# A change to a kernel

A Trainium2 kernel in raw Bass. Each change is traced through the code before it is run; then its result is given, and at the end why.

## The inputs

The reference program's inputs, by name, type and shape:

~~~text
x: float32 [50000, 96]
src: int32 [50000]
dst: int32 [50000]
edge_attr_32: float32 [50000, 32]
L0_gnn_W: float32 [96, 96]
L0_gnn_b: float32 [96]
L1_gnn_W1_msg: float32 [96, 96]
L1_gnn_W1_edge: float32 [32, 96]
L1_gnn_W1_root: float32 [96, 96]
L1_gnn_b1: float32 [96]
L1_gnn_W2_msg: float32 [96, 96]
L1_gnn_W2_edge: float32 [32, 96]
L1_gnn_W2_root: float32 [96, 96]
L1_gnn_b2: float32 [96]
L2_gnn_W: float32 [96, 96]
L2_gnn_b: float32 [96]
L3_gnn_W: float32 [96, 96]
L3_gnn_att_src: float32 [96]
L3_gnn_att_dst: float32 [96]
L3_gnn_bias: float32 [96]
~~~

## The kernel

This version passes the check below. Parts that the changes do not touch are left out, as marked.

~~~python
import numpy as np
import concourse.bass as bass
from concourse import mybir
from contextlib import ExitStack
F32 = mybir.dt.float32
I32 = mybir.dt.int32
F16 = mybir.dt.float16
ALU = mybir.AluOpType
ACT = mybir.ActivationFunctionType
D = 96
DE = 32
Q = 8
# ... lines 13 to 31 left out
LEAK = 0.01
# ... lines 33 to 55 left out
def width(c):
    return STARTS[c + 1] - STARTS[c]
def span(c):
    return slice(STARTS[c], STARTS[c + 1])
def part_of(table, c):
    if c < NL:
        return table[0:EP, :].rearrange("(p k) d -> p k d", p=128)[:, span(c), :]
    return table[EP:TR, :].rearrange("(p k) d -> p k d", k=1)
def sums_of(hist, c):
    return hist.rearrange("(p k) d -> p k d", p=128)[:, span(c), :]
# ... lines 66 to 98 left out
def clear(sp, sems):
# ... lines 100 to 102 left out
    for first, last in zip(firsts, lasts):
        sp.sem_clear(range(first, last + 1))
def turn(pe, psum, tile_of, n, ident):
    for q in range(n):
        last = pe.transpose(psum[0:D, q * 128:(q + 1) * 128], tile_of(q), ident[:, :])
    return last
# ... lines 109 to 120 left out
def norm_stats(dve, tile_of, n, st, mv, u, done):
# ... lines 122 to 124 left out
    for q in range(n):
        last = dve.bn_aggr(mv[:, u, q, :], st[:, q, :])
    last.then_inc(done, 1)
# ... lines 128 to 130 left out
def norm_apply(act, tile_of, out_of, rstd, shift, u, n):
    for q in range(n):
        last = act.activation(out_of(q), tile_of(q), ACT.Identity, bias=shift[:, u, q:q + 1],
                              scale=rstd[:, u, q:q + 1])
    return last
def segment_kernel(nc, x, src_k, dst_ext, dst_before, starts, edge_k, W0, b0, W1m, W1e, W1r, b1, W2m, W2e, W2r, b2,
                   Wg, bg, Wa, att, ba, out):
    ctx = ExitStack()
    with ctx:
# ... lines 140 to 156 left out
        k.before = sb("before", [128, 128])
# ... lines 158 to 168 left out
        k.lastok = sb("lastok", [128, K])
# ... lines 170 to 173 left out
        k.through = sb("through", [D, 128])
# ... lines 175 to 182 left out
        k.O = sb("O", [128, K + 1, D])
# ... lines 184 to 194 left out
def numbering(nc, k, stage, src_k, dst_ext, x, xraw):
    EXACT = 3
    ctx = ExitStack()
    with ctx:
# ... lines 199 to 206 left out
        last = sb("last", [128, K])
# ... lines 208 to 301 left out
        def _(dve):
# ... lines 303 to 308 left out
            dve.tensor_scalar(last[:, :], k.next_same[:, :], -1.0, 1.0, ALU.mult, ALU.add)
            dve.drain()
            dve.tensor_tensor_scan(upto[:, :], last[:, :], last[:, :], 0.0, ALU.add, ALU.max)\
               .then_inc(totals, 1)
            dve.drain()
            dve.tensor_tensor(lasts[:, :], upto[:, :], last[:, :], ALU.subtract)
            dve.tensor_copy(lasti[:, :], last[:, :])
# ... lines 316 to 324 left out
            dve.scalar_tensor_tensor(hi[:, :], hi[:, :], 1.0, last[:, :], ALU.add, ALU.mult)
# ... lines 326 to 410 left out
def entry(nc, k, stage, x, dst_before, starts, xs):
# ... lines 412 to 420 left out
    with ctx:
# ... lines 422 to 440 left out
        after = sb("after", [128, 128])
# ... lines 442 to 451 left out
        spare = k.O[:, HELD_BACK * Q:LATE * Q, :].rearrange("p a b -> p (a b)")
        turned_hi = k.O[:, LATE * Q:K, :].rearrange("p a b -> p (a b)")[:, 0:TILES * 64].bitcast(F16)
        halves = lambda at, n: spare[:, at // 2:(at + n) // 2].bitcast(F16)
        width = 2 * HOT * KP
# ... lines 456 to 462 left out
        psS, psA, psB, psI, psC, psT = ps("psS"), ps("psA"), ps("psB"), ps("psI"), ps("psC"), ps("psT")
# ... lines 464 to 514 left out
        def _(pool):
# ... lines 516 to 519 left out
            for c in range(LATE):
# ... lines 521 to 525 left out
                for q in range(tiles(c)):
                    at = cols(c).start + q
                    pool.indirect_dma_start(k.O[:, at, :], None, x,
# ... lines 529 to 531 left out
        def _(dve):
# ... lines 533 to 559 left out
            dve.tensor_tensor(k.lastok[:, :], t[:, 0:K], k.dead[:, :], ALU.subtract)
# ... lines 561 to 663 left out
        def _(act):
            act.wait_ge(keyed, 1)
            for c in range(NHOT + 1):
# ... lines 667 to 677 left out
                if c < GROUPS:
                    act.wait_ge(src_turned, c + 1)
                    act.activation(turned_hi[:, c * HOT * 128:(c + 1) * HOT * 128], psT[:, :], ACT.Copy)\
# ... lines 681 to 693 left out
        def _(pe):
            for c in range(NHOT + 1):
                u, n = c % 2, hots(c)
                first, final = c == 0, c == NHOT
                if c < NHOT:
                    pe.wait_ge(s_hot, c + 1)
                    if c < GROUPS:
# ... lines 701 to 704 left out
                        for q in range(n):
                            turned = pe.matmul(psT[:, q * 128:(q + 1) * 128], hot_s_hi[:, u, q, :], ident_16[:, :],
# ... lines 707 to 732 left out
def layer0(nc, k, stage, old, x, xraw, xs, hist, t1, r1, W0, b0, Wm, Wr, b):
# ... lines 734 to 736 left out
    with ctx:
# ... lines 738 to 748 left out
        F = sb("F", [128, 1, YW])
        inv = sb("inv", [128, 4, Q])
# ... lines 751 to 758 left out
        N = psN[:, :].rearrange("p (q d) -> p q d", q=Q)
        P = psP[:, :].rearrange("p (b d) -> p b d", b=4)
# ... lines 761 to 823 left out
        def _(pool):
            for c in range(LATE, NCH + 1):
                for q in range(tiles(c)):
                    at = cols(c).start + q
                    pool.indirect_dma_start(k.O[:, at, :], None, x,
# ... lines 829 to 847 left out
        def _(dve):
# ... lines 849 to 851 left out
            def chain(c):
                S = tile(c)
                if c < RAW:
                    dve.wait_ge(raw_in[c % SLOTS], 16 * (c // SLOTS + 1))
                    dve.memset(S[:, :, COUNT:YW], 1.0)
                    dve.tensor_tensor(S[:, :, 0:D], S[:, :, 0:D],
                                      k.raw_factor[:, span(c)].unsqueeze(2).to_broadcast([128, Q, D]), ALU.mult)
                else:
                    dve.wait_ge(gathered.of(c), gathered.by(c))
                    dve.tensor_copy(k.src[:, span(c)], S[:, :, ROW])
# ... lines 862 to 876 left out
            def join(c):
                u, n, v = c % 2, width(c), inv[:, c % 4, 0:width(c)]
                block = STARTS[c] // Q if c < NL else NCH
                if c == NL or STARTS[c] % Q == 0:
# ... lines 881 to 885 left out
                    for q in range(0, tiles(block), 2):
                        a, n2 = cols(block).start + q, min(2, tiles(block) - q)
                        dve.tensor_tensor(k.O[:, a:a + n2, :], k.O[:, a:a + n2, :],
# ... lines 889 to 892 left out
                if c < NL:
                    dve.tensor_tensor(v, v, k.lastok[:, span(c)], ALU.mult)
                    dve.drain()
                dve.wait_ge(mixed, c + 1)
                for q in range(n):
                    at = STARTS[c] + q
                    last = dve.scalar_tensor_tensor(k.O[:, at, :], N[:, q, 0:D], inv[:, c % 4, q:q + 1],
                                                    k.O[:, at, :], ALU.mult, ALU.add)
                last.then_inc(joined, 1)
                dve.drain()
                norm_stats(dve, lambda q: k.O[:, STARTS[c] + q, :], n, st, mv, u, measured)
# ... lines 904 to 925 left out
        def _(act):
            def count(c):
# ... lines 928 to 930 left out
                act.activation(inv[:, c % 4, 0:width(c)], tile(c)[:, :, COUNT], ACT.Sqrt).then_inc(counted, 1)
# ... lines 932 to 935 left out
            def apply(c):
                act.wait_ge(factored, c + 1)
                own = lambda q: k.O[:, STARTS[c] + q, :]
# ... lines 939 to 946 left out
            def take(c):
# ... lines 948 to 951 left out
                if width(c) > 1:
                    to = tr_out[:, u, :, :].rearrange("p (b q) d -> p b (q d)", b=4)
                    for a in range(0, width(c) // 2, 2):
                        z = min(a + 2, width(c) // 2)
                        last = act.activation(to[:, a:z, :], P[:, a:z, 0:4 * D], ACT.Copy)
                    last.then_inc(taken, 1)
# ... lines 958 to 974 left out
        def _(pe):
# ... lines 976 to 985 left out
            def turn_x(c, i):
                pe.wait_ge(normed, c + 1)
                turn_half(c, i, psX, lambda q: k.O[:, STARTS[c] + q, :], copied_x, turned_x)
            def mix(c):
# ... lines 990 to 992 left out
                for q in range(width(c)):
                    last = pe.matmul(N[:, q, 0:D], sT[:, c % 2, q * 128:(q + 1) * 128], w0[:, :], start=True, stop=True)
                last.then_inc(mixed, 1)
            def multiply(c):
# ... lines 997 to 999 left out
                for q in range(width(c)):
                    last = pe.matmul(P[:, q // 2, q % 2 * 2 * D:(q % 2 + 1) * 2 * D],
                                     xT[:, c % 2, q * 128:(q + 1) * 128], w[:, :], start=True, stop=True)
                last.then_inc(multiplied, 1)
# ... lines 1004 to 1017 left out
def layer1(nc, k, stage, old, name, table, root_rows, hist, edge_k, We, to, node):
# ... lines 1019 to 1023 left out
    with ctx:
# ... lines 1025 to 1032 left out
        F = sb("F", [128, 1, D])
        R = sb("R", [128, HELD, Q, D])
# ... lines 1035 to 1037 left out
        if first:
# ... lines 1039 to 1042 left out
            psT, psP = ps("psT", 2), ps("psP", 4)
            P = psP[:, :].rearrange("p (q d) -> p q d", q=Q)
# ... lines 1045 to 1147 left out
        def _(dve):
# ... lines 1149 to 1187 left out
            def join(c):
# ... lines 1189 to 1192 left out
                if c < NL:
                    for q in range(n):
                        at = STARTS[c] + q
                        last = dve.scalar_tensor_tensor(R[:, s, q, :], tile(c)[:, q, :], k.lastok[:, at:at + 1],
                                                        R[:, s, q, :], ALU.mult, ALU.add)
                else:
                    last = dve.tensor_tensor(r, F[:, :, :], r, ALU.add)
                dve.drain()
                if first:
                    for q in range(n):
                        last = dve.scalar_tensor_tensor(r[:, q, :], r[:, q, :], LEAK, r[:, q, :], ALU.mult, ALU.max)
                    last.then_inc(joined, 1)
                else:
                    dve.scalar_tensor_tensor(leaked[:, 0:n, :], r, LEAK, r, ALU.mult, ALU.max).then_inc(joined, 1)
                    dve.drain()
                    dve.tensor_tensor(k.O[:, span(c), :], k.O[:, span(c), :], leaked[:, 0:n, :], ALU.add)
                    dve.drain()
                    norm_stats(dve, lambda q: k.O[:, STARTS[c] + q, :], n, st, mv, c % 2, measured)
# ... lines 1211 to 1238 left out
        def _(act):
# ... lines 1240 to 1242 left out
            def copy(c):
# ... lines 1244 to 1246 left out
                act.activation(xT[0:D, 0:width(c) * 128], psT[0:D, 0:width(c) * 128], ACT.Copy).then_inc(copied, 1)
# ... lines 1248 to 1260 left out
            def apply(c):
                u, n = c % 2, width(c)
                act.wait_ge(factored, c + 1)
                own = lambda q: k.O[:, STARTS[c] + q, :]
# ... lines 1265 to 1268 left out
                act.activation(m[:, 0:n, :], k.O[:, span(c), :], ACT.Relu).then_inc(relued, 1)
# ... lines 1270 to 1281 left out
                    apply(t - 1)
        @block.tensor
        def _(pe):
            pe.wait_ge(weights, 16 * PACK + 48 if first else 16 * PACK)
            pe.wait_ge(ready, 1)
            def edges(c):
                if first:
                    if 1 <= c < NCH:
                        pe.wait_ge(added, c)
                else:
                    if WAYS <= c < NCH:
                        pe.wait_ge(chained, c - WAYS + 1)
                    pe.wait_ge(gathered.of(c), gathered.by(c))
                for a in range(0, width(c), 4):
                    n, at = min(4, width(c) - a), STARTS[c] % Q + a
                    if not first:
                        pe.matmul(V(c)[:, a:a + n, :], k.ident[:, :], tile(c)[:, a:a + n, :], start=True, stop=False,
                                  skip_group_check=True)
                    pe.wait_ge(edge_in[at // 4], 16 * (STARTS[c] // Q + 1))
                    mine = we[:, at % PACK * D:(at % PACK + n) * D].rearrange("p (q d) -> p q d", q=n)
                    pe.matmul(V(c)[:, a:a + n, :], edge[:, at // PACK, :], mine,
                              start=first, stop=True, skip_group_check=not first).then_inc(edged, 1)
            def close():
                pe.wait_ge(chained, NL)
                pe.transpose(psE[0][0:D, 0:128], tile(NL - 1)[:, width(NL - 1) - 1, :], k.ident[:, :]).then_inc(ends_turned, 1)
                pe.wait_ge(ends_chained, 1)
                pe.transpose(psE[0][:, 512:512 + D], chain_out[:, 0:128], k.ident[0:D, 0:D]).then_inc(carried, 1)
            def turn_rows(c):
                pe.wait_ge(joined, c + 1)
                if c >= 1:
                    pe.wait_ge(copied, c)
                turn(pe, psT, lambda q: R[:, c % HELD, q, :], width(c), k.ident).then_inc(turned, 1)
            def multiply(c):
                pe.wait_ge(copied, c + 1)
                if c >= 1:
                    pe.wait_ge(taken_r, c)
                for q in range(width(c)):
                    last = pe.matmul(P[:, q, 0:2 * D], xT[:, q * 128:(q + 1) * 128], w[:, :], start=True, stop=True)
                last.then_inc(multiplied, 1)
            edges(0)
            for t in range(LAST + 1):
                if first and t >= 1:
                    multiply(t - 1)
                for c in entering(t + 1):
                    edges(c)
                if t == NL:
                    close()
                if first and t < NL + 1:
                    turn_rows(t)
def layer2(nc, k, stage, old, table, hist, t4, Wg, bg, Wa, att, ba):
    SLOTS = 3
    W2 = 2 * D
    ctx = ExitStack()
    with ctx:
        def sb(name, shape, dt=F32):
            return ctx.enter_context(nc.sbuf_tensor("l2_" + name, shape, dt))
        def ps(name, banks):
            return ctx.enter_context(nc.psum_tensor("l2_" + name, [128, banks * 512], F32))
        def sem(name):
            return stage.sem("l2_" + name)
        wg = sb("wg", [D + 1, D])
        w4 = sb("w4", [D + 1, D + 2])
        waT = sb("waT", [D, D])
        att_in = sb("att_in", [D, 2])
        G = sb("G", [128, SLOTS, Q, W2])
        F = sb("F", [128, 1, W2])
        inv = sb("inv", [128, 2, Q, D])
        vT = sb("vT", [D + 1, Q * 128])
        xT = sb("xT", [D + 1, Q * 128])
        st = sb("st", [128, Q, 6])
        mv = sb("mv", [128, 2, Q, 2])
        lg = sb("lg", [128, 2, Q])
        rstd = sb("rstd", [128, 2, Q])
        shift = sb("shift", [128, 2, Q])
        t_out = sb("t_out", [128, 2, Q, D + 2])
        carry = sb("carry", [128, W2])
        psT, psX, psN, psP = ps("psT", 2), ps("psX", 2), ps("psN", 2), ps("psP", 2)
        N = psN[:, :].rearrange("p (q d) -> p q d", q=Q)
        W4 = D + 2
        PACK = 5
# ... lines 1362 to 1367 stand in the diff
        ready = sem("ready")
        set_up = sem("set_up")
        widened = sem("widened")
        gathered = Landed(k, "l2", SLOTS)
        kept = [sem(f"kept{s}") for s in range(SLOTS)]
        headed = k.sem("l2_headed")
        chained = sem("chained")
        linked = sem("linked")
        carried = sem("carried")
        copied = sem("copied")
        inverted = sem("inverted")
        joined = sem("joined")
        turned_v = sem("turned_v")
        copied_v = sem("copied_v")
        mixed = sem("mixed")
        added = sem("added")
        measured = sem("measured")
        rooted = sem("rooted")
        factored = sem("factored")
        normed = sem("normed")
        turned_x = sem("turned_x")
        copied_x = sem("copied_x")
        multiplied = sem("multiplied")
        taken = sem("taken")
        taken_own = sem("taken_own")
        stored = [sem(f"stored{u}") for u in range(2)]
        tile = lambda c: place(G, c) if c < NL else F[:, :, :]
        LATE = 0
        LAST = NL + LATE + 5
        block = ctx.enter_context(nc.Block())
        @block.sync
        def _(sp):
            clear(sp, old.sems)
            sp.dma_start(wg[0:D, :], Wg).then_inc(weights, 16)
            sp.dma_start(wg[D:D + 1, :], bg).then_inc(weights, 16)
            sp.dma_start(w4[0:D, 0:D], Wa).then_inc(weights, 16)
            sp.dma_start(att_in[:, :], att).then_inc(weights, 16)
            sp.wait_ge(ready, 1)
            sp.dma_start(w4[D:D + 1, 0:D], ba).then_inc(weights, 16)
            for t in range(LAST + 1):
                if t < NCH - 1:
                    sp.wait_ge(chained, t + 1)
                    sp.dma_start(sums_of(hist, t), tile(t)).then_inc(kept[t % SLOTS], 16)
                for c in due(t - 4, LATE):
                    u, n = c % 2, width(c)
                    sp.wait_ge(taken, c + 1)
                    sp.dma_start(part_of(t4, c), t_out[:, u, 0:n, :]).then_inc(stored[u], 16)
            for u in range(2):
                sp.wait_ge(stored[u], 16 * rounds(NL + 1, u, 2))
        @block.gpsimd
        def _(pool):
            for c in range(NL):
                s = c % SLOTS
                if SLOTS <= c < NCH:
                    pool.wait_ge(joined, c - SLOTS + 1)
                    pool.wait_ge(chained, c - SLOTS + 2)
                    pool.wait_ge(kept[s], 16 * (c // SLOTS))
                for q in range(width(c)):
                    at = STARTS[c] + q
                    pool.indirect_dma_start(tile(c)[:, q, :], None, table,
                                            bass.IndirectOffsetOnAxis(k.src[:, at:at + 1], 0))\
                        .then_inc(gathered.of(c), 16)
            for s in range(SLOTS):
                pool.wait_ge(kept[s], 16 * kept_before(s, SLOTS))
            pool.indirect_dma_start(F[:, 0, :], None, hist, bass.IndirectOffsetOnAxis(k.hrow[:, 0:1], 0))\
                .then_inc(headed, 16)
        @block.vector
        def _(dve):
            dve.memset(w4[D:D + 1, :], 0.0).then_inc(ready, 1)
            dve.memset(vT[D:D + 1, :], 1.0)
            dve.memset(xT[D:D + 1, :], 1.0).then_inc(ready, 1)
            dve.wait_ge(set_up, 1)
            dve.tensor_copy(waT[:, :], psT[0:D, 0:D]).then_inc(widened, 1)
            dve.wait_ge(set_up, 2)
            dve.tensor_copy(w4[0:D, D:D + 2], psX[0:D, 0:2]).then_inc(widened, 1)
            def chain(c):
                S = tile(c)
                dve.wait_ge(gathered.of(c), gathered.by(c))
                dve.drain()
                for q in range(width(c)):
                    at = STARTS[c] + q
                    if at:
                        if q and at > 1:
                            dve.wait_ge(linked, links(c, q - 1))
                        before = S[:, q - 1, :] if q else tile(c - 1)[:, width(c - 1) - 1, :]
                        done = dve.scalar_tensor_tensor(S[:, q, :], before, k.cont[:, at:at + 1], S[:, q, :],
                                                        ALU.mult, ALU.add)
                        done.then_inc(linked if q < width(c) - 1 else chained, 1)
            def close():
                dve.wait_ge(carried, 1)
                dve.tensor_copy(carry[:, :], sums).then_inc(copied, 1)
                dve.wait_ge(headed, 16)
# ... lines 1460 to 1479 stand in the diff
                dve.wait_ge(mixed, c + 1)
                dve.tensor_tensor(k.O[:, span(c), :], k.O[:, span(c), :], N[:, 0:n, 0:D], ALU.add).then_inc(added, 1)
            def measure(c):
                u, n = c % 2, width(c)
                dve.drain()
                norm_stats(dve, lambda q: k.O[:, STARTS[c] + q, :], n, st, mv, u, measured)
            def factors(c):
                dve.wait_ge(rooted, c + 1)
                norm_shift(dve, mv, rstd, shift, c % 2, width(c), factored)
            def take_own(c):
                dve.wait_ge(taken, c + 1)
                dve.tensor_copy(k.own[:, span(c), :], t_out[:, c % 2, 0:width(c), D:D + 2]).then_inc(taken_own, 1)
            for t in range(LAST + 1):
                for c in due(t - 1, LATE):
                    divide(c)
                for c in due(t - 3, LATE):
                    factors(c)
                for c in due(t - 1, LATE):
                    join(c)
                for c in due(t - 5, LATE):
                    take_own(c)
                for c in due(t - 2, LATE):
                    add(c)
                if t == NCH + 1:
                    close()
                for c in entering(t):
                    chain(c)
                for c in due(t - 2, LATE):
                    measure(c)
# ... lines 1509 to 1519 stand in the diff
            def copy_v(c):
                act.wait_ge(turned_v, c + 1)
                if c >= 1:
                    act.wait_ge(mixed, c)
                act.activation(vT[0:D, 0:width(c) * 128], psT[0:D, 0:width(c) * 128], ACT.Copy).then_inc(copied_v, 1)
            def root(c):
                u, n = c % 2, width(c)
                act.wait_ge(measured, c + 1)
                act.activation(lg[:, u, 0:n], mv[:, u, 0:n, 1], ACT.Ln, bias=k.eps[:, :])
                act.drain()
                act.activation(rstd[:, u, 0:n], lg[:, u, 0:n], ACT.Exp, scale=-0.5).then_inc(rooted, 1)
            def apply(c):
                act.wait_ge(factored, c + 1)
                own = lambda q: k.O[:, STARTS[c] + q, :]
                norm_apply(act, own, own, rstd, shift, c % 2, width(c)).then_inc(normed, 1)
            def copy_x(c):
                act.wait_ge(turned_x, c + 1)
                if c >= 1:
                    act.wait_ge(multiplied, c)
                act.activation(xT[0:D, 0:width(c) * 128], psX[0:D, 0:width(c) * 128], ACT.Copy).then_inc(copied_x, 1)
            def take(c):
                u, n = c % 2, width(c)
                act.wait_ge(multiplied, c + 1)
                if c >= 2:
                    act.wait_ge(stored[u], 16 * (c // 2))
                    act.wait_ge(taken_own, c - 1)
                for a, z, P in parts(n):
                    last = act.activation(t_out[:, u, a:z, :], P[:, 0:z - a, :], ACT.Copy)
                last.then_inc(taken, 1)
            act.preload_act_table_set("natural_log_exp_and_others")
            act.wait_ge(ready, 2)
            for t in range(LAST + 1):
                for c in due(t - 3, LATE):
                    apply(c)
                for c in due(t - 4, LATE):
                    take(c)
                for c in due(t - 1, LATE):
                    copy_v(c)
                for c in due(t - 3, LATE):
                    copy_x(c)
                for c in due(t, LATE):
                    invert(c)
                for c in due(t - 2, LATE):
                    root(c)
        @block.tensor
        def _(pe):
            pe.wait_ge(weights, 80)
            pe.wait_ge(ready, 2)
            pe.transpose(psT[0:D, 0:D], w4[0:D, 0:D], k.ident[0:D, 0:D]).then_inc(set_up, 1)
            pe.wait_ge(widened, 1)
            pe.matmul(psX[0:D, 0:2], waT[:, :], att_in[:, :], start=True, stop=True).then_inc(set_up, 1)
            pe.wait_ge(widened, 2)
            def turn_v(c):
                pe.wait_ge(joined, c + 1)
                if c >= 1:
                    pe.wait_ge(copied_v, c)
                turn(pe, psT, lambda q: inv[:, c % 2, q, :], width(c), k.ident).then_inc(turned_v, 1)
            def mix(c):
                pe.wait_ge(copied_v, c + 1)
                if c >= 1:
                    pe.wait_ge(added, c)
                for q in range(width(c)):
                    last = pe.matmul(N[:, q, 0:D], vT[:, q * 128:(q + 1) * 128], wg[:, :], start=True, stop=True)
                last.then_inc(mixed, 1)
            def turn_x(c):
                pe.wait_ge(normed, c + 1)
                if c >= 1:
                    pe.wait_ge(copied_x, c)
                turn(pe, psX, lambda q: k.O[:, STARTS[c] + q, :], width(c), k.ident).then_inc(turned_x, 1)
            def multiply(c):
                pe.wait_ge(copied_x, c + 1)
                if c >= 1:
                    pe.wait_ge(taken, c)
                for a, z, P in parts(width(c)):
                    for q in range(a, z):
                        last = pe.matmul(P[:, q - a, :], xT[:, q * 128:(q + 1) * 128], w4[:, :],
                                         start=True, stop=True)
                last.then_inc(multiplied, 1)
            for t in range(LAST + 1):
                for c in due(t - 4, LATE):
# ... lines 1600 to 1610 left out
def layer3(nc, k, stage, t4, hist, out):
# ... lines 1612 to 1615 left out
    with ctx:
# ... lines 1617 to 1623 left out
        F = sb("F", [128, 1, YW])
# ... lines 1625 to 1651 left out
        psB = ctx.enter_context(nc.psum_tensor("l3_psB", [128, 1024], F32))
# ... lines 1653 to 1695 left out
        def _(pool):
# ... lines 1697 to 1712 left out
            def scatter(c):
                u = c % 2
                pool.wait_ge(normed, c + 1)
                for q in range(width(c)):
                    at = STARTS[c] + q
                    pool.indirect_dma_start(out, bass.IndirectOffsetOnAxis(k.nidx[:, at:at + 1], 0),
                                            k.O[:, at, :], None, bounds_check=NP - 1,
# ... lines 1720 to 1730 left out
        def _(dve):
# ... lines 1732 to 1735 left out
            dve.tensor_tensor(to_score[:, :], k.own[:, 0:K, 1], k.lastok[:, :], ALU.mult)
            dve.tensor_scalar(not_last[:, :], k.lastok[:, :], -1.0, BIG, ALU.add, ALU.mult)
# ... lines 1738 to 1747 left out
            def score(c):
# ... lines 1749 to 1754 left out
                dve.tensor_tensor(e[:, 0:n], S[:, :, SCORE], to_score[:, span(c)], ALU.add)
# ... lines 1756 to 1758 left out
                dve.tensor_tensor_scan(now, k.restart[:, span(c)], e[:, 0:n], top[:, at:at + 1], ALU.add, ALU.max)
# ... lines 1760 to 1762 left out
                dve.tensor_tensor(dd[:, u, 2, 0:n], now, not_last[:, span(c)], ALU.add)
# ... lines 1764 to 1766 left out
                dve.tensor_tensor(dd[:, u, 0, 0:n], dd[:, u, 0, 0:n], k.restart[:, span(c)], ALU.add)
                compare(c)
            def compare(c):
                u, n = c % 2, width(c)
                dve.tensor_tensor(mx[:, u, 0:n], dd[:, u, 2, 0:n], own_score[:, span(c)], ALU.max)
                dve.drain()
                dve.tensor_tensor(dd[:, u, 2, 0:n], dd[:, u, 2, 0:n], mx[:, u, 0:n], ALU.subtract)
                dve.tensor_tensor(dd[:, u, 3, 0:n], own_score[:, span(c)], mx[:, u, 0:n], ALU.subtract)\
# ... lines 1775 to 1844 left out
            def measure(c):
                u, n = c % 2, width(c)
                dve.wait_ge(tanhed, c + 1)
                dve.tensor_tensor(e_out[:, c % 3, 0:n, :], tanhs[:, 0:n, :], k.O[:, span(c), :], ALU.add)\
# ... lines 1849 to 1872 left out
        def _(act):
# ... lines 1874 to 1897 left out
            def apply(c):
                u, n = c % 2, width(c)
                act.wait_ge(factored, c + 1)
                norm_apply(act, lambda q: e_out[:, c % 3, q, :], lambda q: k.O[:, STARTS[c] + q, :], rstd, shift, u, n)\
# ... lines 1902 to 1956 left out
~~~

## The check

Each version is built for the chip and then run in the instruction-level simulator with its race detector on. The run must end, and the outputs must be finite and agree with the reference within bounds. A version can fail by a data race, a semaphore race, a deadlock, NaN or inf, wrong values, a read of memory that it has not written, or a refusal by the build. The simulator fills memory that was never written with NaN and refuses most reads of bytes that still belong to an earlier tile. The race detector takes semaphore waits and drains, with what follows from them, as order. Queue order serves between TensorE's matmuls and transposes, except in the row-tile case below; on another engine it does not order a compute instruction's write after an earlier compute instruction's read, whatever the distance. It also counts as data races, when nothing orders them, two engines on one PSUM bank and 32-partition quadrant, reads included; two matmuls from different row tiles of one tiling mode into one bank and quadrant; and two Pool instructions in which different Q7 cores both read or both write the same 16 partitions, the cores being counted from each operand's start partition. A wait on an engine's compute instruction covers its earlier compute instructions. Most reads of SBUF or PSUM bytes last written under another tensor's name are refused, padding included.

## Change 1, to the kernel above

~~~diff
--- before.py
+++ after.py
@@ -1362,6 +1362,7 @@
         P0 = psP[:, 0:PACK * W4].rearrange("p (q d) -> p q d", q=PACK)
         P1 = psP[:, 512:512 + (Q - PACK) * W4].rearrange("p (q d) -> p q d", q=Q - PACK)
         sums = psT[:, 512:512 + W2]
+        shares = psT[:, :].rearrange("p (q d) -> p q d", q=Q)[:, :, 0:D]
         def parts(n):
             return [(0, min(n, PACK), P0)] + ([(PACK, n, P1)] if n > PACK else [])
         weights = sem("weights")
@@ -1460,20 +1461,19 @@
                 select_head(dve, k, F, tile, W2)
                 dve.tensor_tensor(F[:, 0, :], F[:, 0, :], carry[:, :], ALU.add).then_inc(chained, 1)
             def divide(c):
-                v = inv[:, c % 2, 0:width(c), :]
+                v = shares[:, 0:width(c), :]
                 dve.wait_ge(inverted, c + 1)
                 dve.tensor_tensor(v, v, tile(c)[:, :, D:W2], ALU.mult)
             def join(c):
                 u, n = c % 2, width(c)
-                v = inv[:, u, 0:n, :]
                 dve.drain()
                 if c < NL:
                     for q in range(n):
                         at = STARTS[c] + q
-                        last = dve.scalar_tensor_tensor(inv[:, u, q, :], inv[:, u, q, :], k.lastok[:, at:at + 1],
+                        last = dve.scalar_tensor_tensor(inv[:, u, q, :], shares[:, q, :], k.lastok[:, at:at + 1],
                                                         k.O[:, at, :], ALU.mult, ALU.add)
                 else:
-                    last = dve.tensor_tensor(v, v, k.O[:, span(c), :], ALU.add)
+                    last = dve.tensor_tensor(inv[:, u, 0:n, :], shares[:, 0:n, :], k.O[:, span(c), :], ALU.add)
                 last.then_inc(joined, 1)
             def add(c):
                 n = width(c)
@@ -1509,11 +1509,8 @@
         @block.scalar
         def _(act):
             def invert(c):
-                u, n = c % 2, width(c)
-                v = inv[:, u, 0:n, :]
+                v = shares[:, 0:width(c), :]
                 act.wait_ge(chained, c + 1)
-                if c >= 2:
-                    act.wait_ge(turned_v, c - 1)
                 act.activation(v, tile(c)[:, :, 0:D], ACT.Ln)
                 act.drain()
                 act.activation(v, v, ACT.Exp, scale=-1.0).then_inc(inverted, 1)
~~~

### Trace

1. The hunks.
- Hunk 1: new view `shares` of `psT`, shape [128, 8, 96]. With `psT` at [128, 1024] fp32 and `Q = 8`, slot q covers columns q*128 to q*128+95. Slots 0 to 3 lie in bank 0 and slots 4 to 7 in bank 1.
- Hunk 2: `divide` works in place on `shares` (PSUM) instead of `inv[:, c % 2]`. `join` reads `shares` and writes `inv[:, u]`. Semaphores touched: `inverted`, `joined`.
- Hunk 3: `invert` writes `shares` from ScalarE. The wait `act.wait_ge(turned_v, c - 1)` is removed. Semaphores touched: `chained`, `inverted`, `turned_v`.

2. Legality of the new operands. ScalarE writes fp32 to PSUM and reads it back in the `Exp`, with `act.drain()` between. `divide` has one PSUM input (`v`) and one SBUF input. `join` has `shares` as its only PSUM tensor input, while `k.O` and the scalar `k.lastok` are in SBUF. The Trainium skill, "PSUM — Partial Sum Buffer", allows VectorE one tensor input from PSUM and requires 4-byte dtypes for engine writes, and both conditions hold. No allocation is added. The view spans both banks with a step of 128 elements inside the 1024-element row. Nothing here calls for a refusal.

3. First writer under the name. `invert(c)` writes `shares[:, 0:width(c), :]` of tensor `l2_psT` before `divide(c)` reads it, ordered by `dve.wait_ge(inverted, c + 1)`. `inv[:, u, q, :]` is now first written by `join`, and `turn_v` reads it after `pe.wait_ge(joined, c + 1)`. No unwritten bytes are read.

4. All users of `psT` after the change.
- PE setup transpose into `psT[0:D, 0:D]`, and the DVE copy to `waT`.
- PE `turn_v(c)` writes `psT[0:D, q*128:(q+1)*128]` for q below `width(c)`.
- ACT `copy_v(c)` reads `psT[0:D, 0:width(c)*128]`.
- DVE `close` reads `sums = psT[:, 512:704]`.
- New: ACT `invert` writes, DVE `divide` reads and writes, DVE `join` reads.

`shares` has one copy, where `inv` had two by `c % 2`. It overlaps the `turn_v` output on partitions 0 to 95, columns q*128 to q*128+95.

5. Loop order. The definition of `due` is left out. `due(t - j, 0)` is read as chunk t − j where that chunk exists, which fits the waits `c + 1` throughout.
- ACT, trip t: `apply(t-3)`, `take(t-4)`, `copy_v(t-1)`, `copy_x(t-3)`, `invert(t)`, `root(t-2)`.
- DVE, trip t: `divide(t-1)`, `factors(t-3)`, `join(t-1)`, `take_own(t-5)`, `add(t-2)`, `chain` of `entering(t)`, `measure(t-2)`.

6. Trip 0: does `invert(0)` collide with the setup use of bank 0? It waits `chained >= 1`, raised by the last instruction of `chain(0)` on DVE. That instruction follows both setup copies in the DVE stream, and the first copy waited on `set_up >= 1`. A wait on an engine's compute instruction covers its earlier compute instructions, so the transpose and the `waT` copy are ordered before `invert(0)`. Closed by `act.wait_ge(chained, c + 1)`.

7. Chunk 0 through the engines. `invert(0)` raises `inverted` to 1. `divide(0)` waits for it, and `join(0)` begins with `dve.drain()`. The last `join` instruction raises `joined` to 1. `turn_v(0)` waits `joined >= 1`, so PE overwrites `psT` only after every DVE read of `shares` for chunk 0. PE then raises `turned_v` to 1, and `copy_v(0)` waits `turned_v >= 1`. This chain is ordered link by link.

8. Does `invert(c)` overwrite `shares` while DVE still uses it for chunk c − 1, or while PE writes `turn_v(c-1)`? On ACT trip c, `copy_v(c-1)` stands before `invert(c)` and holds `act.wait_ge(turned_v, c)`. That wait follows `turn_v(c-1)`, which followed `joined >= c`. For c = 1: `turned_v >= 1` implies `join(0)` and the transposes are complete. The same holds for c = 5 with `turned_v >= 5`. Both cross-engine pairs are closed.

9. The removed wait. `turned_v >= c - 1` protected `inv[:, u]` against `turn_v(c-2)` still reading it. The writer of `inv[:, u]` is now `join(c)` on DVE. `join(c)` follows `divide(c)`, which waits `inverted >= c + 1`. `invert(c)` came after the wait `turned_v >= c` of step 8, which is stronger than c − 1. For c = 2: `turned_v >= 2` covers `turn_v(0)`, the reader of `inv[:, 0]`. The order carries through, so the removal alone does no harm.

10. Neighbours on ScalarE: `copy_v(c-1)` reads `psT`, and the `Ln` of `invert(c)` writes `psT`. What orders the write after the read? The check states that queue order outside TensorE does not order a write after an earlier read, whatever the distance, so a wait or a drain is needed. Trip 1 by hand:
- `copy_v(0)`: waits `turned_v >= 1`, then `act.activation(vT[0:D, 0:width(c) * 128], psT[0:D, 0:width(c) * 128], ACT.Copy).then_inc(copied_v, 1)`.
- `copy_x(-2)`, `apply(-2)` and `take(-3)` do not exist.
- `invert(1)`: waits `chained >= 2`, then `act.activation(v, tile(c)[:, :, 0:D], ACT.Ln)` into `shares`. The `act.drain()` comes after the `Ln`, not before it.

Both instructions touch partitions 0 to 95, columns 0 to 95, at the least. ACT never waits on `copied_v`.

11. Does `chained >= 2` imply that `copy_v(0)` has finished? The only printed wait on `copied_v` leading back to DVE runs `copy_v(c)`, `mix(c)` (`pe.wait_ge(copied_v, c + 1)`), `add(c)` (`dve.wait_ge(mixed, c + 1)`). `add(0)` stands on DVE trip 2. The definition of `entering` is left out. The dependencies bound it: `divide(1)` opens DVE trip 2 and needs `inverted >= 2`, so `invert(1)` needs `chain(1)` issued on trip 1 or earlier. `chain(1)` therefore precedes `add(0)` in the DVE stream. Before it DVE has waited only on `set_up`, `gathered`, `linked` and `inverted >= 1`. `gathered` for chunks below `SLOTS = 3` comes from Pool DMAs issued with no wait. None of these passes through `copied_v >= 1`. The read in `copy_v(0)` and the write in `invert(1)` are unordered.

12. Middle trip, c = 5. Between `copy_v(4)` and `invert(5)` stands `copy_x(2)`, with waits `turned_x >= 3` and `multiplied >= 2` and no drain. `chain(5)` precedes `add(4)` by the argument of step 11. The position of `mix` in the PE loop is left out, so a transitive order through `turned_x` on later trips cannot be settled. Trip 1 has no `copy_x` and does not depend on it.

13. The end. `close` on DVE trip NCH + 1 reads `sums` in bank 1, which overlaps slots 4 and 5 of `shares`. The PE writer of `sums` is left out, so its order against `invert`, `divide` and `join` of the last chunks is open. This comes after trip 1 in any case.

14. Deadlock. No wait was added and one was removed, and all increments remain. The semaphore counts are unchanged, so no new cycle and no new ambiguous wait arises.

15. Weighing. The operands are legal and the cross-engine pairs on `psT` in steady state are closed by the chain `inverted`, `joined`, `turned_v`. The write-after-read on ScalarE between `copy_v(0)` and the `Ln` of `invert(1)` has neither wait nor drain, and it is present on every schedule at the second trip. A clash with `sums` is only possible and lies later. The run is expected to stop with a data race on `psT`.

Verdict before the run: it fails with a data race (chance of passing: 7 in 100).

### Result

The version failed with a data race.

~~~text
RaceCondition: Single-core race (core 0)
WRITE(l2_psT) without proper synchronization with prior op READ(l2_psT) which is Activation instruction #2356, but this WRITE is only synchronized with Activation instructions through #2355.
Prior Instruction I-30695 : ACT Activation wait:S[l2_turned_v]>=1 out=[dt.float32@l2_vT_set:[[1024, 96], [1, 1024]]] in=[dt.float32@l2_psT_set:[[1024, 96], [1, 1024]], 0, 1, 0] func=ActivationFunctionType.Copy  update:S[l2_copied_v]++1
Current Instruction I-30697 : ACT Activation wait:S[l2_chained]>=2 out=[dt.float32@l2_psT_set:[[1024, 128], [128, 8], [1, 96]]] in=[dt.float32@l2_G_set+1536:[[4608, 128], [192, 8], [1, 96]], 0, 1, 0] func=ActivationFunctionType.Ln 
~~~

## Trying a fix

Steps 10 and 11 found this: #2356 is `copy_v(0)`, waiting `l2_turned_v>=1`, and the write is the `Ln` of `invert(1)`, waiting `l2_chained>=2`, covered only through #2355. A drain before the `Ln` supplies the missing order for every chunk, without restoring a wait on `turned_v`.

~~~diff
--- before.py
+++ after.py
@@ -1512,4 +1512,5 @@
                 v = shares[:, 0:width(c), :]
                 act.wait_ge(chained, c + 1)
+                act.drain()
                 act.activation(v, tile(c)[:, :, 0:D], ACT.Ln)
                 act.drain()
~~~

The drain puts the read of `copy_v(c-1)` before the `Ln` of `invert(c)`; `divide(c)` follows through `inverted`. It adds no count and no cycle. The remaining risk is `sums` in bank 1: the PE lines that write it are left out. If the last chunks are at most four wide, which is likely, their `shares` stay in bank 0 and do not meet it. A pass is the likelier outcome. Chance of passing: 80 in 100.

The patched version passed the check.

The run confirms that `act.drain()` before the `Ln` removes the reported race; the patched version was not run on a chip. For c ≥ 3 the drain also ends `copy_x(c-3)` before the `Ln`, an overlap the fault did not require giving up. A drain at the end of `copy_v` would spare it; that placement was not run. The forecast's width of the last chunks is a guess at left-out lines, and the pass does not prove it.

## Why change 1 failed

The rule comes from the check: on ScalarE, queue order does not order a write after an earlier read. In the kernel before the change `invert` wrote `inv`, and on these trips `psT` was rewritten by `turn_v` behind `pe.wait_ge(copied_v, c)`.

Harm on a chip is unsettled and not run. The Trainium skill, "PSUM — Partial Sum Buffer", calls the ScalarE queue strict FIFO.

The trace in hindsight. Step 10 decided it, and step 11 showed that `chained >= 2` does not pass through `copied_v`. One clause of step 11 is false: the wait in `mix` is not the only printed wait on `copied_v` that leads back to DVE. `pe.wait_ge(copied_v, c)` in `turn_v` does so too, through `turned_v`, ScalarE and `inverted`. For `copy_v(0)` that path reaches DVE at `divide(2)`, after `chain(1)`, so the conclusion stands.

Step 4's list of all users of `psT` omits the left-out writer of `sums`, which step 13 names. Steps 5 and 11 rested on the left-out `due` and `entering`; the waits in the message agree with the reading of `due`, and the reported race agrees with the bound put on `entering`. The access patterns give width 8 for both chunks, so the overlap covers all 8 slots.

Step 13 left the clash with `sums` open: the patched version keeps those lines and the simulator reported nothing there. Step 12's doubt about later trips is not settled by the failing run; the drain covers every c ≥ 1.

To carry over. When a change moves the scratch of an engine other than TensorE into a buffer that the same engine already reads, list that engine's earlier reads of the buffer, at whatever distance, and check that each new write follows them through a semaphore wait or a drain, not through queue order alone.
